# A change to a kernel

A Trainium2 kernel in Tile for eight cores. Each change is traced through the code before it is run; then its result is given, and at the end why.

## The inputs

From the reference program:

~~~python
kernel_name = 'mk_adaln_d1_jaxref_r8_604416'
~~~

The reference program's inputs, by name, type and shape, before any split over the cores:

~~~text
L0_attn_x: bfloat16 [32, 256, 128]
L0_attn_w_qkv: bfloat16 [384, 128]
L0_attn_b_qkv: bfloat16 [384]
L0_attn_w1_write: bfloat16 [64, 128]
L0_attn_w2_write: bfloat16 [64, 128]
L0_attn_w1_read: bfloat16 [64, 128]
L0_attn_w2_read: bfloat16 [64, 128]
L0_attn_w_out: bfloat16 [128, 128]
L0_attn_b_out: bfloat16 [128]
L0_attn_decay_logits: bfloat16 [16]
L0_attn_bias_scale: bfloat16 [16]
L0_ffn_Wg: bfloat16 [128, 8]
L0_ffn_W1: bfloat16 [8, 128, 256]
L0_ffn_W2: bfloat16 [8, 128, 256]
L0_ffn_W3: bfloat16 [8, 256, 128]
L0_c: bfloat16 [32, 128]
L0_wmod: bfloat16 [128, 768]
~~~

## The kernel

This version passes the check below.

~~~python
from concourse import mybir
import concourse.bass as bass
A = mybir.AluOpType
AF = mybir.ActivationFunctionType
AX = mybir.AxisListType
F = mybir.dt.float32
BF = mybir.dt.bfloat16
HF = mybir.dt.float16
SH = ("core_a", "core_b", "hbm")
def input_shard_spec():
    return {"L0_attn_x": (SH, None, None), "L0_c": (SH, None)}
def bcast(ap, axis, n):
    ap = ap.unsqueeze(axis)
    shape = list(ap.shape)
    shape[axis] = n
    return ap.to_broadcast(shape)
def kernel(tc, ins, outs):
    nc = tc.nc
    V, S, G, T = nc.vector, nc.scalar, nc.gpsimd, nc.tensor
    NB = 4
    x_d = ins["L0_attn_x"]
    out_v = outs[0].rearrange("(r b) (p n) d -> b p r (n d)", r=8, n=2)
    from contextlib import ExitStack
    with ExitStack() as es:
        cp = es.enter_context(tc.sbuf_pool(name="const", bufs=1))
        wk = es.enter_context(tc.sbuf_pool(name="work", bufs=2))
        big = es.enter_context(tc.sbuf_pool(name="big", bufs=3))
        dr = es.enter_context(tc.tile_pool(name="dram", bufs=1, space=bass.MemoryType.DRAM))
        ET = mybir.EngineType
        ms = es.enter_context(ExitStack())
        ms.enter_context(tc.manual_schedule(engines={ET.PE, ET.Activation, ET.DVE, ET.Pool, ET.SP}))
        x = cp.tile([128, NB, 2, 128], BF, name="x")
        def load_x(eng, b0, b1):
            eng.dma_start(out=x[:, b0:b1].rearrange("p b n d -> p b (n d)"), in_=x_d[b0:b1].rearrange("b (p n) d -> p b (n d)", n=2))
        c_sb = cp.tile([4, 128], BF, name="c_sb")
        wmod = cp.tile([128, 768], BF, name="wmod")
        wraw = cp.tile([128, 5, 128], BF, name="wraw")
        load_x(nc.sync, 0, 1)
        S.dma_start(out=c_sb[:], in_=ins["L0_c"][:, :])
        S.dma_start(out=wmod[:], in_=ins["L0_wmod"][:, :])
        S.preload_act_table_set("natural_log_exp_and_others")
        G.dma_start(out=wraw[:, 0:3, :], in_=ins["L0_attn_w_qkv"].rearrange("(s p) d -> p s d", p=128))
        for i, nm in enumerate(["w1_read", "w2_read", "w1_write", "w2_write"]):
            nc.sync.dma_start(out=wraw[64 * (i % 2):64 * (i % 2) + 64, 3 + i // 2, :], in_=ins["L0_attn_" + nm][:, :])
        bq = cp.tile([128, 384], BF, name="bq")
        V.memset(bq[:], 0.0)
        nc.sync.dma_start(out=bq[0:1, :], in_=ins["L0_attn_b_qkv"][:].unsqueeze(0))
        dl = cp.tile([128, 2, 16], BF, name="dl")
        nc.sync.dma_start(out=dl[:, 0, :], in_=ins["L0_attn_decay_logits"][:].partition_broadcast(128))
        nc.sync.dma_start(out=dl[:, 1, :], in_=ins["L0_attn_bias_scale"][:].partition_broadcast(128))
        load_x(nc.sync, 1, 4)
        woT = cp.tile([128, 128], BF, name="woT")
        nc.sync.dma_start_transpose(woT[:].unsqueeze(1), ins["L0_attn_w_out"][:, :])
        bout = cp.tile([1, 128], BF, name="bout")
        wg = cp.tile([128, 8], BF, name="wg")
        w1 = cp.tile([128, 8, 256], BF, name="w1")
        w2 = cp.tile([128, 8, 256], BF, name="w2")
        w3 = cp.tile([128, 8, 2, 128], BF, name="w3")
        gbo = cp.tile([128, NB, 128], HF, name="gbo")
        tieb = cp.tile([128, 8], F, name="tieb")
        mhalf = cp.tile([128, 2], F, name="mhalf")
        euler = cp.tile([128, 2], F, name="euler")
        nc.sync.dma_start(out=bout[:], in_=ins["L0_attn_b_out"][:].unsqueeze(0))
        nc.sync.dma_start(out=wg[:], in_=ins["L0_ffn_Wg"][:, :])
        nc.sync.dma_start(out=w3[:].rearrange("p e k d -> p (e k) d"), in_=ins["L0_ffn_W3"].rearrange("e (k p) d -> p (e k) d", p=128))
        ident = cp.tile([128, 128], BF, name="ident")
        G.memset(ident[:].bitcast(F), 0.0)
        G.affine_select(ident[:], ident[:], pattern=[[1, 128]], compare_op=A.not_equal, fill=1.0, base=0, channel_multiplier=-1)
        epst = cp.tile([128, 1], F, name="epst")
        V.memset(epst[:], 1e-5)
        onesb = cp.tile([128, 1], BF, name="onesb")
        V.memset(onesb[:], 1.0)
        row0 = cp.tile([128, 128], HF, name="row0")
        V.memset(row0[:], 0.0)
        V.memset(row0[0:1, :], 1.0)
        hT = [cp.tile([128, 257], HF, name=f"hT{b}") for b in range(NB)]
        for b in range(NB):
            V.memset(hT[b][:, 0:1], 0.0)
        identh = cp.tile([128, 128], HF, name="identh")
        K2 = [cp.tile([128, 8, 128], BF, name=f"K2_{i}") for i in range(2)]
        x1 = [cp.tile([128, 2, 128], F, name=f"x1_{b}") for b in range(NB)]
        h2T = [cp.tile([128, 256], HF, name=f"h2T{b}") for b in range(NB)]
        hw = [cp.tile([128, 8, 256], BF, name=f"hw{b}") for b in range(NB)]
        ys = [cp.tile([128, 256], BF, name=f"ys{b}") for b in range(NB)]
        ev = [cp.tile([128, 8, 256], BF, name=f"ev{b}") for b in range(NB)]
        WB = [cp.tile([128, 8, 256], BF, name=f"wb{i}") for i in range(2)]
        gab = cp.tile([128, NB, 2, 128], F, name="gab")
        wo = cp.tile([128, NB, 128], HF, name="wo")
        mod = cp.tile([128, 6, 4], F, name="mod")
        wqkvT = cp.tile([128, 384], BF, name="wqkvT")
        wl = cp.tile([128, 2, 2, 6, 16], BF, name="wl")
        fac = cp.tile([128, 2, 2, 16], F, name="fac")
        wmf = cp.tile([128, 2, 128], F, name="wmf")
        scT = cp.tile([128, 4], F, name="scT")
        scb = cp.tile([128, 4], BF, name="scb")
        rcs = cp.tile([128, NB + 1, 32], F, name="rcs")
        oki = cp.tile([1, 1], mybir.dt.int32, name="oki")
        with tc.psum_pool(name="psU", bufs=1) as pu, tc.psum_pool(name="psA", bufs=1) as ps:
            def mt(shape, dt, name, tag="p"):
                return ps.tile(shape, dt, name=name, tag=tag, bufs={"p": 2, "z": 1}[tag])
            def stats(src, mv, n):
                st = wk.tile([128, n, 6], F, name="st", bufs=3)
                for i in range(n):
                    V.bn_stats(st[:, i, :], src[:, i, :])
                for i in range(n):
                    V.bn_aggr(mv[:, i, :], st[:, i, :])
            xn = [cp.tile([128, 2, 128], HF, name=f"xn{b}") for b in range(NB)]
            mv1 = cp.tile([128, NB, 2, 2], F, name="mv1")
            rs1 = cp.tile([128, NB, 2], F, name="rs1")
            nm1 = cp.tile([128, NB, 2], F, name="nm1")
            def norm1(b0, b1, E):
                for b in range(b0, b1):
                    stats(x[:, b], mv1[:, b], 2)
                rs, nm = rs1[:, b0:b1].rearrange("p b n -> p (b n)"), nm1[:, b0:b1].rearrange("p b n -> p (b n)")
                mv = mv1[:, b0:b1].rearrange("p b n s -> p (b n) s")
                if b0:
                    yield
                S.activation(rs, mv[:, :, 1], AF.Ln, bias=epst[:])
                S.activation(rs, rs, AF.Exp, scale=-0.5)
                yield
                V.scalar_tensor_tensor(nm, mv[:, :, 0], -1.0, rs, op0=A.mult, op1=A.mult)
                for b in range(b0, b1):
                    for n in range(2):
                        E.tensor_scalar(xn[b][:, n, :], x[:, b, n, :], rs1[:, b, n:n + 1], nm1[:, b, n:n + 1], op0=A.mult, op1=A.add)
                yield
            ctp = mt([128, 4], BF, "ctp")
            T.transpose(ctp[:], c_sb[:], ident[0:4, 0:4])
            ce = cp.tile([128, 4], F, name="ce")
            S.activation(ce[:], ctp[:], AF.Exp, scale=-1.0)
            n0 = norm1(0, 1, V)
            next(n0)
            V.tensor_scalar_add(ce[:], ce[:], 1.0)
            V.reciprocal(ce[:], ce[:])
            V.tensor_tensor(scb[:], ctp[:], ce[:], op=A.mult)
            V.tensor_tensor(scT[:], ctp[:], ce[:], op=A.mult)
            next(n0)
            mp = mt([128, 6, 4], F, "mp", "z")
            for j in (0, 1, 3, 4):
                T.matmul(mp[:, j, :], lhsT=wmod[:, j * 128:(j + 1) * 128], rhs=scb[:], start=True, stop=True)
            tl = mt([128, 2, 128], BF, "tl")
            for i in range(2):
                T.transpose(tl[:, i, :], wraw[:, 3 + i, :], ident[:])
            mpv = mp[:].rearrange("p (a j) b -> p a j b", a=2)
            mov = mod[:].rearrange("p (a j) b -> p a j b", a=2)
            V.tensor_copy(mov[:, :, 0, :], mpv[:, :, 0, :])
            V.tensor_scalar_add(mov[:, :, 1, :], mpv[:, :, 1, :], 1.0)
            for rw in range(2):
                src = tl[:, rw, :].rearrange("p (w h c) -> p w c h", w=2, c=4)
                for w in range(2):
                    (S.copy if rw else V.tensor_copy)(wl[:, rw, w, 0:4, :], src[:, w])
                    (S.copy if rw else V.tensor_copy)(wl[:, rw, w, 4:6, :], src[:, w, 1:3, :])
            def w_qkv():
                tp = mt([128, 3, 128], BF, "tp", "z")
                for i in range(3):
                    T.transpose(tp[:, i, :], wraw[:, i, :], ident[:])
                S.mul(wqkvT[:, 0:128], tp[:, 0, :], 8 ** -0.5)
                S.copy(wqkvT[:, 128:384], tp[:, 1:3, :].rearrange("p a b -> p (a b)"))
            qtok = [cp.tile([128, 2, 2112], BF, name=f"qtok{i}") for i in range(2)]
            ktok = [cp.tile([128, 2, 8, 128], BF, name=f"ktok{i}") for i in range(2)]
            vtok = [cp.tile([128, 2, 16, 9], HF, name=f"vtok{b}") for b in range(NB)]
            msk = cp.tile([128, 2, 64], BF, name="msk")
            pos = cp.tile([128, 2], F, name="pos")
            G.iota(pos[:], pattern=[[128, 2]], base=-128, channel_multiplier=1, allow_small_or_imprecise_dtypes=True)
            def zero_tok(i):
                for kb in range(2):
                    G.memset(qtok[i][:, kb, 0:2048].rearrange("p (h x) -> p h x", x=128)[:, :, 0:64].bitcast(F), 0.0)
                    G.memset(ktok[i][:, kb, :, 0:64].bitcast(F), 0.0)
            def mask_tok(i, E, kbs=(0, 1)):
                cpy = S.copy if E is S else E.tensor_copy
                for kb in kbs:
                    cpy(qtok[i][:, kb, 0:2048].rearrange("p (h x) -> p h x", x=128)[:, :, 64:128], bcast(msk[:, 0], 1, 16))
                    cpy(ktok[i][:, kb, :, 64:128], bcast(msk[:, 1], 1, 8))
            G.memset(msk[:], 0.0)
            G.memset(msk[:, 1, 0:31], 1.0)
            G.affine_select(msk[:, 0, 0:31], msk[:, 0, 0:31], pattern=[[-4, 31]], compare_op=A.is_ge, fill=-1e36, base=-4, channel_multiplier=1)
            G.affine_select(msk[:, 1, 0:31], msk[:, 1, 0:31], pattern=[[-4, 31]], compare_op=A.is_ge, fill=0.0, base=-4, channel_multiplier=1)
            for j in range(4):
                G.affine_select(msk[:, 0, 31:63], msk[:, 0, 31:63], pattern=[[-4, 32]], compare_op=A.not_equal, fill=2.0 ** (-34 * (j - 2)), base=-j, channel_multiplier=1)
                G.affine_select(msk[:, 1, 31:63], msk[:, 1, 31:63], pattern=[[-4, 32]], compare_op=A.not_equal, fill=-2.0 ** (17 + 34 * (j - 2)), base=-j, channel_multiplier=1)
            zero_tok(0)
            for b in range(NB):
                G.memset(vtok[b][:, :, :, 8:9], 1.0)
            for i in range(2):
                G.memset(K2[i][64:128].rearrange("p i x -> p (i x)").bitcast(F), 0.0)
            lnd = cp.tile([128, 16], F, name="lnd")
            lnc = cp.tile([128, 16], F, name="lnc")
            arg = cp.tile([128, 2, 2, 16], F, name="arg")
            def decay():
                V.tensor_scalar_max(lnd[:], dl[:, 0, :], -40.0)
                S.activation(lnd[:], lnd[:], AF.Exp, scale=-1.0)
                S.activation(lnd[:], lnd[:], AF.Ln, bias=1.0)
                yield
                V.tensor_scalar_min(lnc[:], lnd[:], 0.51)
                yield
                for kb in range(2):
                    G.tensor_scalar(arg[:, kb, 0, :], lnc[:], pos[:, kb:kb + 1], -1.0, op0=A.mult, op1=A.mult)
                    G.tensor_scalar(arg[:, kb, 1, :], lnc[:], pos[:, kb:kb + 1], 1.0, op0=A.mult, op1=A.mult)
                S.activation(fac[:], arg[:], AF.Exp)
                yield
                V.tensor_tensor(fac[:, :, 0, :], fac[:, :, 0, :], bcast(dl[:, 1, :], 1, 2), op=A.mult)
                yield
            def guard_decay():
                G.tensor_scalar(rcs[:, NB, 0:16], lnd[:], 1e20 / 0.51, 1e-20, op0=A.mult, op1=A.add)
                G.tensor_copy(rcs[:, NB, 16:32], rcs[:, NB, 0:16])
            def late_setup():
                V.tensor_copy(identh[:], ident[:])
                G.memset(mhalf[:], -0.5)
                G.memset(euler[:], 2.718281828459045)
                G.iota(tieb[:], pattern=[[1, 8]], base=0, channel_multiplier=0, allow_small_or_imprecise_dtypes=True)
                G.tensor_scalar(tieb[:], tieb[:], -1e-6, 0.0, op0=A.mult, op1=A.add)
                G.memset(gbo[:].bitcast(F), 0.0)
                S.copy(wmf[:], wmod[:].rearrange("p (a j d) -> p a j d", a=2, j=3)[:, :, 2])
                yield
                gp = mt([4, 2, 128], F, "gp", "z")
                for i in range(2):
                    T.matmul(gp[:, i, :], lhsT=scT[:], rhs=wmf[:, i], start=True, stop=True)
                yield
                gm = cp.tile([4, 2, 128], F, name="gm")
                gs = cp.tile([4, 2, 128], F, name="gs")
                gv = cp.tile([4, 2, 128], F, name="gv")
                V.tensor_scalar(gs[:], gp[:], 0.0, 2.0, op0=A.is_ge, op1=A.mult)
                S.copy(gv[:], gp[:])
                V.scalar_tensor_tensor(gm[:], gv[:], -1.0, gv[:], op0=A.mult, op1=A.max)
                V.tensor_scalar_max(gm[:], gm[:], 0.25)
                V.scalar_tensor_tensor(gm[:], gs[:], -1.0, gm[:], op0=A.add, op1=A.mult)
                yield
                gd = dr.tile([4, 256], F, name="gd")
                G.dma_start(out=gd[:], in_=gm[:].rearrange("b a d -> b (a d)"))
                yield
                G.dma_start(out=gab[:].rearrange("p b a d -> p (b a d)"), in_=gd[:].rearrange("b x -> (b x)").partition_broadcast(128))
                for _ in range(3):
                    yield
                G.tensor_tensor(gbo[0:1], gab[0:1, :, 0, :], bcast(bout[:], 1, NB), op=A.mult)
                V.tensor_tensor(wo[:], gab[:, :, 0, :], bcast(woT[:], 1, NB), op=A.mult)
                yield
            res = {}
            def q_(v, o):
                return v[..., o:o + 8]
            def proj(b, kb, P, qkv, tag):
                cur = hT[b][:, 1 + 128 * kb:129 + 128 * kb]
                prv = hT[b][:, 128 * kb:128 + 128 * kb]
                pb = mt([128, 2, 6, 2, 16], F, "pb", tag)
                pbv = pb[:].rearrange("p w c r h -> p (w c) r h")
                T.matmul(pbv[:, :, 0, :], lhsT=cur, rhs=wl[:, 0].rearrange("p w c h -> p (w c h)"), start=True, stop=True)
                T.matmul(pbv[:, 6:12, 1, :], lhsT=cur, rhs=wl[:, 1, 1].rearrange("p c h -> p (c h)"), start=True, stop=True)
                T.matmul(pbv[:, 0:6, 1, :], lhsT=prv, rhs=wl[:, 1, 0].rearrange("p c h -> p (c h)"), start=True, stop=True)
                S.copy(P[:].rearrange("p w c k r h -> p (w c) k (r h)")[:, :, kb, :], pbv.rearrange("p w r h -> p w (r h)"))
                pa = mt([128, 384], F, "pa", tag)
                T.matmul(pa[:], lhsT=cur, rhs=wqkvT[:], start=True, stop=False)
                T.matmul(pa[:], lhsT=row0[:], rhs=bq[:], start=False, stop=True)
                if kb == 0:
                    V.tensor_copy(qkv[:, kb, :], pa[:])
                else:
                    S.copy(qkv[:, kb, :], pa[:])
            def phase_p(b):
                E = V
                xp = mt([128, 256], F, "xp")
                xpv = xp[:].rearrange("p (q n) -> p n q", n=2)
                for n in range(2):
                    T.matmul(xpv[:, n, :], lhsT=xn[b][:, n, :], rhs=ident[:], start=True, stop=True)
                if b == 0:
                    w_qkv()
                yield
                V.tensor_scalar(hT[b][:, 1:257], xp[:], mod[:, 1, b:b + 1], mod[:, 0, b:b + 1], op0=A.mult, op1=A.add)
                if b == 0:
                    V.tensor_scalar_mul(bq[0:1, 0:128], bq[0:1, 0:128], 8 ** -0.5)
                yield
                q, k, v = qtok[b % 2], ktok[b % 2], vtok[b]
                P = wk.tile([128, 2, 6, 2, 2, 16], BF, name="P")
                qkv = wk.tile([128, 2, 384], F, name="qkv")
                qv = q[:].rearrange("p k (w y) -> p k w y", w=2)[:, :, :, 0:1024].rearrange("p k w (i x) -> p k w i x", x=128)
                kv = k[:, :, :, 0:64].rearrange("p k i (w x) -> p k w i x", w=2)
                q5 = qkv[:, :, 0:128].rearrange("p k (w i e) -> p k w i e", w=2, e=8)
                k5 = qkv[:, :, 128:256].rearrange("p k (w i e) -> p k w i e", w=2, e=8)
                def split(kb, what="hl"):
                    cpy = S.copy if b == 0 and kb == 1 else G.tensor_copy
                    if "h" in what:
                        for w in range(2):
                            cpy(qv[:, kb, w, :, 0:16].rearrange("p i (r e) -> p i r e", r=2), bcast(q5[:, kb, w], 2, 2))
                            cpy(kv[:, kb, w].rearrange("p i (r e) -> p i r e", r=4)[:, :, 0:3:2, :], bcast(k5[:, kb, w], 2, 2))
                    if "l" not in what:
                        return
                    G.tensor_tensor(q_(qv[:, kb], 16), q5[:, kb], q_(qv[:, kb], 0), op=A.subtract)
                    G.tensor_tensor(q_(kv[:, kb], 8), k5[:, kb], q_(kv[:, kb], 0), op=A.subtract)
                for kb in range(2):
                    proj(b, kb, P, qkv, "p")
                    yield
                p1 = P[:, 0].rearrange("p c k r h -> p c (k r h)")
                p2 = P[:, 1].rearrange("p c k r h -> p c (k r h)")
                L = wk.tile([128, 6, 64], BF, name="L")
                Y = wk.tile([128, 6, 64], BF, name="Y")
                split(0)
                V.tensor_tensor(Y[:, 0:3], p1[:, 1:4], bcast(p2[:, 0], 1, 3), op=A.mult)
                V.tensor_tensor(Y[:, 3:6], p1[:, 3:6], p2[:, 2:5], op=A.mult)
                V.tensor_tensor(L[:, 0:3], bcast(p1[:, 0], 1, 3), p2[:, 1:4], op=A.mult)
                V.tensor_tensor(L[:, 3:6], p1[:, 2:5], p2[:, 3:6], op=A.mult)
                if b < 2:
                    yield
                V.tensor_tensor(L[:], L[:], Y[:], op=A.subtract)
                V.tensor_tensor(Y[:], L[:], L[:], op=A.mult)
                split(1, "hl" if b else "h")
                if b < 2:
                    yield
                if b == 0:
                    split(1, "l")
                ss = wk.tile([128, 64], F, name="ss")
                V.tensor_reduce(ss[:], Y[:].rearrange("p c m -> p m c"), axis=AX.X, op=A.add)
                V.tensor_scalar_max(ss[:], ss[:], 1e-24)
                yield
                S.activation(ss[:], ss[:], AF.Ln)
                S.activation(ss[:], ss[:], AF.Exp, scale=-0.5)
                qk = wk.tile([128, 2, 16, 8], F, name="qk")
                qf = qkv[:, :, 0:128].rearrange("p k (h e) -> p k h e", e=8)
                kf = qkv[:, :, 128:256].rearrange("p k (h e) -> p k h e", e=8)
                V.tensor_tensor(qk[:], qf, kf, op=A.mult)
                yield
                g = wk.tile([128, 2, 2, 16], F, name="g")
                V.tensor_tensor(g[:].rearrange("p k r h -> p (k r h)"), ss[:], fac[:].rearrange("p k r h -> p (k r h)"), op=A.mult)
                Lv = L[:].rearrange("p c (k r w i) -> p k r w i c", k=2, r=2, w=2)
                gv_ = g[:].rearrange("p k r (w i) -> p k r w i", w=2)
                Q = wk.tile([128, 2, 16, 128], BF, name="Q", bufs=3)
                K = wk.tile([128, 2, 8, 128], BF, name="K", bufs=3)
                vd = wk.tile([128, 32, 9], BF, name="vd")
                res[b] = (Q, K, vd)
                for kb in range(2):
                    V.tensor_tensor(kv[:, kb, :, :, 24:27], Lv[:, kb, 1, :, :, 3:6], bcast(gv_[:, kb, 1], 3, 3), op=A.mult)
                    V.tensor_tensor(kv[:, kb, :, :, 27:30], Lv[:, kb, 1, :, :, 0:3], bcast(gv_[:, kb, 1], 3, 3), op=A.mult)
                    V.tensor_tensor(qv[:, kb, :, :, 24:30], Lv[:, kb, 0], bcast(gv_[:, kb, 0], 3, 6), op=A.mult)
                nc.sync.dma_start_transpose(K[:, 0], k[:, 0].rearrange("p i x -> p (i x)"))
                nc.sync.dma_start_transpose(Q[:, 0, 0:8], q[:, 0, 0:1024])
                nc.sync.dma_start_transpose(Q[:, 0, 8:16], q[:, 0, 1024:2048])
                nc.sync.dma_start_transpose(Q[:, 1], q[:, 1, 0:2048])
                nc.sync.dma_start_transpose(K[:, 1], k[:, 1].rearrange("p i x -> p (i x)"))
                yield
                pd = wk.tile([128, 32], F, name="pd")
                V.tensor_reduce(pd[:], qk[:].rearrange("p k h e -> p (k h) e"), axis=AX.X, op=A.add)
                V.tensor_scalar(pd[:], pd[:], -80.0, 80.0, op0=A.max, op1=A.min)
                V.tensor_copy(v[:, :, :, 0:8], qkv[:, :, 256:384].rearrange("p k (h e) -> p k h e", e=8))
                yield
                S.activation(pd[:], pd[:], AF.Exp)
                yield
                G.tensor_tensor(vd[:], v[:].rearrange("p k h e -> p (k h) e"), bcast(pd[:], 2, 9), op=A.mult)
                yield
                V.tensor_copy(K2[b % 2][0:64], K[0:64, 0])
                yield
            TY = ((0, 0), (0, 1), (1, 1))
            su, pt = {}, {}
            def a_su(s):
                b, ty, h0 = s // 6, s % 6 // 2, 8 * (s % 2)
                Q, K, vd = res[b]
                kb, qb = TY[ty]
                ks = K2[b % 2] if ty == 1 else K[:, kb]
                u = su[s] = pu.tile([128, 8, 128], F, name="su", offset=4096 * (s % 2))
                for m in range(8):
                    T.matmul(u[:, m, :], lhsT=ks[:, m, :], rhs=Q[:, qb, h0 + m, :], start=m % 4 == 0, stop=m % 4 == 3, skip_group_check=True)
            def a_exp(s):
                p = pt[s] = big.tile([128, 8, 128], BF, name="pt", bufs=4)
                S.activation(p[:].rearrange("p m q -> p (m q)"), su.pop(s)[:].rearrange("p m q -> p (m q)"), AF.Exp)
            def a_pv(s):
                b, ty, h0 = s // 6, s % 6 // 2, 8 * (s % 2)
                kb, qb = TY[ty]
                if s % 6 == 0:
                    vd = res[b][2]
                    op = res[b, "op"] = ps.tile([128, 2, 16, 9], F, name="op", tag="op", bufs=1)
                    T.matmul(op[:].rearrange("p k h e -> p (k h e)"), lhsT=ident[:], rhs=vd[:].rearrange("p m e -> p (m e)"), start=True, stop=False, skip_group_check=True)
                op, p = res[b, "op"], pt.pop(s)
                for m in range(8):
                    T.matmul(op[:, qb, h0 + m, :], lhsT=p[:, m, :], rhs=vtok[b][:, kb, h0 + m, :], start=False, stop=s % 6 == 5 and m == 7, skip_group_check=True)
            def phase_z(b):
                op = res[b, "op"]
                om = op[:].rearrange("p k h e -> p (k h) e")
                rc = rcs[:, b]
                V.reciprocal(rc, om[:, :, 8])
                o = wk.tile([128, 2, 128], HF, name="o")
                V.tensor_tensor(o[:].rearrange("p k (h e) -> p (k h) e", e=8), om[:, :, 0:8], bcast(rc, 2, 8), op=A.mult)
                yield
                to = mt([128, 2, 128], HF, "to", "z")
                for kb in range(2):
                    T.transpose(to[:, kb, :], o[:, kb, :], identh[:])
                oT = wk.tile([128, 256], HF, name="oT")
                V.tensor_copy(oT[:], to[:].rearrange("p k t -> p (k t)"))
                yield
                wp = mt([128, 2, 128], F, "wp", "z")
                for n in range(2):
                    T.matmul(wp[:, n, :], lhsT=row0[:], rhs=gbo[:, b, :], start=True, stop=False)
                    T.matmul(wp[:, n, :], lhsT=oT[:].rearrange("p (q n) -> p n q", n=2)[:, n, :], rhs=wo[:, b, :], start=False, stop=True)
                V.tensor_tensor(x1[b][:], wp[:], x[:, b], op=A.add)
                mv = wk.tile([128, 2, 2], F, name="mv")
                rs = wk.tile([128, 2], F, name="rs")
                nm = wk.tile([128, 2], F, name="nm")
                stats(x1[b], mv, 2)
                yield
                if b < NB - 1:
                    S.activation(rs[:], mv[:, :, 1], AF.Ln, bias=epst[:])
                    S.activation(rs[:], rs[:], AF.Exp, scale=-0.5)
                else:
                    G.tensor_scalar(rs[:], mv[:, :, 1], 1.0, 1e-5, op0=A.mult, op1=A.add)
                    G.tensor_tensor(rs[:], rs[:], mhalf[:], op=A.pow)
                V.scalar_tensor_tensor(nm[:], mv[:, :, 0], -1.0, rs[:], op0=A.mult, op1=A.mult)
                xn2 = wk.tile([128, 2, 128], HF, name="xn2")
                for n in range(2):
                    V.tensor_scalar(xn2[:, n, :], x1[b][:, n, :], rs[:, n:n + 1], nm[:, n:n + 1], op0=A.mult, op1=A.add)
                yield
                th = mt([128, 2, 128], HF, "th", "z")
                for n in range(2):
                    T.transpose(th[:, n, :], xn2[:, n, :], identh[:])
                V.tensor_scalar(h2T[b][:], th[:].rearrange("p n t -> p (n t)"), mod[:, 4, b:b + 1], mod[:, 3, b:b + 1], op0=A.mult, op1=A.add)
                yield
                lp = mt([128, 2, 8], F, "lp", "z")
                for n in range(2):
                    T.matmul(lp[:, n, :], lhsT=h2T[b][:, 128 * n:128 * n + 128], rhs=wg[:], start=True, stop=True)
                lg = wk.tile([128, 2, 8], F, name="lg")
                V.tensor_tensor(lg[:], lp[:], bcast(tieb[:], 1, 2), op=A.add)
                mx = wk.tile([128, 2, 8], F, name="mx")
                for n in range(2):
                    V.max(mx[:, n, :], lg[:, n, :])
                ed = wk.tile([128, 2], F, name="ed")
                V.tensor_tensor(ed[:], mx[:, :, 1], mx[:, :, 0], op=A.subtract)
                yield
                if b < NB - 1:
                    S.activation(ed[:], ed[:], AF.Exp)
                else:
                    G.tensor_tensor(ed[:], euler[:], ed[:], op=A.pow)
                k1 = wk.tile([128, 2, 8], F, name="k1")
                k2 = wk.tile([128, 2, 8], F, name="k2")
                V.tensor_tensor(k2[:], lg[:], mx[:, :, 1:2].to_broadcast([128, 2, 8]), op=A.is_ge)
                V.tensor_tensor(k1[:], lg[:], mx[:, :, 0:1].to_broadcast([128, 2, 8]), op=A.is_ge)
                wt = wk.tile([128, 3, 2], F, name="wt")
                V.tensor_scalar_add(wt[:, 0], ed[:], 1.0)
                V.reciprocal(wt[:, 0], wt[:, 0])
                V.tensor_tensor(wt[:, 1], ed[:], wt[:, 0], op=A.mult)
                V.tensor_tensor(wt[:, 2], wt[:, 0], wt[:, 1], op=A.subtract)
                cw = wk.tile([128, 2, 8], BF, name="cw")
                V.tensor_tensor(k2[:], k2[:], bcast(wt[:, 1], 2, 8), op=A.mult)
                V.tensor_tensor(k1[:], k1[:], bcast(wt[:, 2], 2, 8), op=A.mult)
                V.tensor_tensor(cw[:], k1[:], k2[:], op=A.add)
                yield
                tcw = mt([8, 2, 128], BF, "tcw", "z")
                for n in range(2):
                    T.transpose(tcw[:, n, :], cw[:, n, :], ident[:])
                cwT = wk.tile([8, 256], BF, name="cwT")
                V.tensor_copy(cwT[:], tcw[:].rearrange("p n t -> p (n t)"))
                cd = dr.tile([8, 256], BF, name=f"cd{b}")
                nc.sync.dma_start(out=cd[:], in_=cwT[:])
                for _ in range(3):
                    yield
                wb = WB[b % 2]
                nc.sync.dma_start(out=wb[:].rearrange("p e t -> p (e t)"), in_=cd[:].rearrange("e t -> (e t)").partition_broadcast(128))
                res[b, "wb"] = wb
                if b < NB - 1:
                    for _ in range(4):
                        yield
                    scale_h(b)
                    yield
            def scale_h(b):
                G.tensor_tensor(hw[b][:], res[b, "wb"][:], bcast(h2T[b][:], 1, 8), op=A.mult)
            M, U = {}, {}
            H = [[cp.tile([128, 2, 256], BF, name=f"{nm}{i}") for nm in ("silu", "hh")] for i in range(3)]
            def m_uv(j):
                if j < 2:
                    U[j] = pu.tile([128, 2, 256], F, name="u", offset=4096 * j), pu.tile([128, 2, 256], F, name="v", offset=4096 * j + 2048)
                uv(j, *U[j % 2])
            def uv(j, u, v):
                b, e = j // 8, j % 8
                for m in range(2):
                    T.matmul(u[:, m, :], lhsT=w1[:, e, 128 * m:128 * m + 128], rhs=h2T[b][:], start=True, stop=True)
                for m in range(2):
                    T.matmul(v[:, m, :], lhsT=w2[:, e, 128 * m:128 * m + 128], rhs=hw[b][:, e, :], start=True, stop=True)
            def m_act(j):
                act(*U[j % 2], *H[j % 3])
            def act(u, v, sl, hh):
                S.activation(sl[:], u[:], AF.Silu)
                V.tensor_tensor(hh[:], sl[:], v[:], op=A.mult)
            def m_y(j):
                b, e = j // 8, j % 8
                if j == 0:
                    M["y", b] = mt([128, 2, 128], F, "yp")
                mm_y(j, M["y", b % 2], H[j % 3][1])
            def mm_y(j, yp, hh):
                e = j % 8
                for m in range(2):
                    for n in range(2):
                        T.matmul(yp[:, n, :], lhsT=hh[:, m, 128 * n:128 * n + 128], rhs=w3[:, e, m, :], start=(e == 0 and n == 0 and m == 0), stop=(e == 7 and m == 1), skip_group_check=True)
            def m_out(b):
                yt = wk.tile([128, 2, 128], F, name="yt")
                V.tensor_tensor(yt[:], M["y", b % 2][:], bcast(gab[:, b, 1, :], 1, 2), op=A.mult)
                (V if b == NB - 1 else G).tensor_tensor(ys[b][:].rearrange("p (n d) -> p n d", n=2), yt[:], x1[b][:], op=A.add)
            def m_slot(j, last):
                if j + 1 <= last:
                    m_uv(j + 1)
                if j >= 1:
                    m_y(j - 1)
                if j <= last:
                    m_act(j)
                if j % 8 == 0 and j:
                    m_out(j // 8 - 1)
            def fallback():
                with tc.sbuf_pool(name="fb", bufs=1) as fp:
                    dm = fp.tile([128, 256], F, name="dm")
                    past = fp.tile([128, 256], F, name="past")
                    neg = fp.tile([128, 256], F, name="neg")
                    G.iota(dm[:], pattern=[[-1, 256]], base=128, channel_multiplier=1, allow_small_or_imprecise_dtypes=True)
                    V.tensor_scalar(past[:], dm[:], 0.0, None, op0=A.is_gt)
                    V.tensor_scalar(neg[:], dm[:], 0.0, -1e30, op0=A.is_lt, op1=A.mult)
                    V.tensor_scalar_max(dm[:], dm[:], 0.0)
                    lf = fp.tile([128, 16], F, name="lf")
                    la = fp.tile([128, 16], F, name="la")
                    V.tensor_scalar_mul(lf[:], dl[:, 0, :], -1.0)
                    V.tensor_tensor(la[:], lf[:], dl[:, 0, :], op=A.max)
                    S.activation(la[:], la[:], AF.Exp, scale=-1.0)
                    S.activation(la[:], la[:], AF.Ln, bias=1.0)
                    V.scalar_tensor_tensor(lf[:], lf[:], 0.0, la[:], op0=A.max, op1=A.add)
                    zr = fp.tile([128, 288], BF, name="zr")
                    G.memset(zr[:], 0.0)
                    for i in range(2):
                        G.memset(qtok[i][:], 0.0)
                    G.memset(ktok[0][:], 0.0)
                    k = ktok[0]
                    qs, ql = [t_[:].rearrange("p k (w y) -> p k w y", w=2)[:, :, :, 0:1024].rearrange("p k w (i x) -> p k w i x", x=128) for t_ in qtok]
                    kv = k[:, :, :, 0:64].rearrange("p k i (w x) -> p k w i x", w=2)
                    for b in range(NB):
                        fb_attn(b, fp, dm, past, neg, lf, zr, qs, ql, kv)
                        for _ in phase_z(b):
                            pass
                    scale_h(NB - 1)
                    for j in range(8):
                        uv(j, *U[1])
                        act(*U[1], *H[j % 3])
                        if j < 7:
                            mm_y(j, M["y", 0], H[j % 3][1])
                    uv(8, *U[0])
            def fb_attn(b, fp, dm, past, neg, lf, zr, qs, ql, kv):
                P = wk.tile([128, 2, 6, 2, 2, 16], BF, name="P")
                qkv = wk.tile([128, 2, 384], F, name="qkv")
                q5 = qkv[:, :, 0:128].rearrange("p k (w i e) -> p k w i e", w=2, e=8)
                k5 = qkv[:, :, 128:256].rearrange("p k (w i e) -> p k w i e", w=2, e=8)
                for kb in range(2):
                    proj(b, kb, P, qkv, "z")
                    for r in range(2):
                        V.tensor_copy(q_(qs[:, kb], 8 * r), q5[:, kb])
                        V.tensor_copy(q_(kv[:, kb], 16 * r), k5[:, kb])
                    V.tensor_tensor(q_(qs[:, kb], 16), q5[:, kb], q_(qs[:, kb], 0), op=A.subtract)
                    V.tensor_tensor(q_(kv[:, kb], 8), k5[:, kb], q_(kv[:, kb], 0), op=A.subtract)
                p1 = P[:, 0].rearrange("p c k r h -> p c (k r h)")
                p2 = P[:, 1].rearrange("p c k r h -> p c (k r h)")
                L = wk.tile([128, 6, 64], BF, name="L")
                Y = wk.tile([128, 6, 64], BF, name="Y")
                V.tensor_tensor(Y[:, 0:3], p1[:, 1:4], bcast(p2[:, 0], 1, 3), op=A.mult)
                V.tensor_tensor(Y[:, 3:6], p1[:, 3:6], p2[:, 2:5], op=A.mult)
                V.tensor_tensor(L[:, 0:3], bcast(p1[:, 0], 1, 3), p2[:, 1:4], op=A.mult)
                V.tensor_tensor(L[:, 3:6], p1[:, 2:5], p2[:, 3:6], op=A.mult)
                V.tensor_tensor(L[:], L[:], Y[:], op=A.subtract)
                V.tensor_tensor(Y[:], L[:], L[:], op=A.mult)
                ss = wk.tile([128, 64], F, name="ss")
                V.tensor_reduce(ss[:], Y[:].rearrange("p c m -> p m c"), axis=AX.X, op=A.add)
                V.tensor_scalar_max(ss[:], ss[:], 1e-24)
                S.activation(ss[:], ss[:], AF.Ln)
                S.activation(ss[:], ss[:], AF.Exp, scale=-0.5)
                g4 = ss[:].rearrange("p (k r h) -> p k r h", k=2, r=2)
                V.tensor_tensor(g4[:, :, 0, :], g4[:, :, 0, :], bcast(dl[:, 1, :], 1, 2), op=A.mult)
                Lv = L[:].rearrange("p c (k r w i) -> p k r w i c", k=2, r=2, w=2)
                gv_ = g4.rearrange("p k r (w i) -> p k r w i", w=2)
                for kb in range(2):
                    V.tensor_tensor(kv[:, kb, :, :, 24:27], Lv[:, kb, 1, :, :, 3:6], bcast(gv_[:, kb, 1], 3, 3), op=A.mult)
                    V.tensor_tensor(kv[:, kb, :, :, 27:30], Lv[:, kb, 1, :, :, 0:3], bcast(gv_[:, kb, 1], 3, 3), op=A.mult)
                    V.tensor_tensor(ql[:, kb, :, :, 24:30], Lv[:, kb, 0], bcast(gv_[:, kb, 0], 3, 6), op=A.mult)
                QS = wk.tile([128, 2, 16, 128], BF, name="Q", bufs=3)
                QL = wk.tile([128, 2, 16, 128], BF, name="Q", bufs=3)
                K = wk.tile([128, 2, 8, 128], BF, name="K", bufs=3)
                for kb in range(2):
                    for dst, t_, w in ((K, ktok[0][:, kb].rearrange("p i x -> p (i x)"), 0), (QS, qtok[0][:, kb], 0), (QS, qtok[0][:, kb], 1), (QL, qtok[1][:, kb], 0), (QL, qtok[1][:, kb], 1)):
                        tz = mt([128, 8, 128], BF, "tz", "z")
                        for i in range(8):
                            T.transpose(tz[:, i, :], t_[:, 1024 * w + 128 * i:1024 * w + 128 * i + 128], ident[:])
                        V.tensor_copy(dst[:, kb, 8 * w:8 * w + 8, :], tz[:])
                op = res[b, "op"] = ps.tile([128, 2, 16, 9], F, name="op", tag="op", bufs=1)
                T.matmul(op[:].rearrange("p k h e -> p (k h e)"), lhsT=ident[:], rhs=zr[:], start=True, stop=False, skip_group_check=True)
                for qb in range(2):
                    j0 = 128 - 128 * qb
                    for h0 in range(0, 16, 2):
                        sd, si = U[1]
                        for m in range(2):
                            for kb in range(qb + 1):
                                j = j0 + 128 * kb
                                T.matmul(sd[:, m, j:j + 128], lhsT=QS[:, qb, h0 + m, :], rhs=K[:, kb, (h0 + m) % 8, :], start=True, stop=True)
                                T.matmul(si[:, m, j:j + 128], lhsT=QL[:, qb, h0 + m, :], rhs=K[:, kb, (h0 + m) % 8, :], start=True, stop=True)
                        W = fp.tile([128, 2, 256], F, name="W")
                        lt = fp.tile([128, 2, 256], F, name="lt")
                        pr = fp.tile([128, 2, 256], BF, name="pr")
                        mx = fp.tile([128, 2], F, name="mxf")
                        n = 256 - j0
                        for m in range(2):
                            V.tensor_scalar(W[:, m, j0:], dm[:, j0:], lf[:, h0 + m:h0 + m + 1], None, op0=A.mult)
                        S.activation(W[:, :, j0:], W[:, :, j0:], AF.Exp, scale=-1.0)
                        V.tensor_tensor(W[:, :, j0:], W[:, :, j0:], bcast(past[:, j0:], 1, 2), op=A.mult)
                        V.tensor_tensor(lt[:, :, j0:], W[:, :, j0:], si[:, :, j0:], op=A.mult)
                        V.tensor_tensor(lt[:, :, j0:], lt[:, :, j0:], sd[:, :, j0:], op=A.add)
                        V.tensor_tensor(lt[:, :, j0:], lt[:, :, j0:], bcast(neg[:, j0:], 1, 2), op=A.add)
                        V.tensor_reduce(mx[:], lt[:, :, j0:], axis=AX.X, op=A.max)
                        V.tensor_tensor(lt[:, :, j0:], lt[:, :, j0:], bcast(mx[:], 2, n), op=A.subtract)
                        S.activation(pr[:, :, j0:], lt[:, :, j0:], AF.Exp)
                        tz = mt([128, 2, 2, 128], BF, "tz", "z")
                        pT = fp.tile([128, 2, 2, 128], BF, name="pT")
                        for m in range(2):
                            for kb in range(qb + 1):
                                T.transpose(tz[:, m, kb, :], pr[:, m, j0 + 128 * kb:j0 + 128 * kb + 128], ident[:])
                        V.tensor_copy(pT[:, :, 0:qb + 1, :], tz[:, :, 0:qb + 1, :])
                        for m in range(2):
                            for kb in range(qb + 1):
                                T.matmul(op[:, qb, h0 + m, :], lhsT=pT[:, m, kb, :], rhs=vtok[b][:, kb, h0 + m, :], start=False, stop=qb == 1 and h0 == 14 and m == 1 and kb == 1, skip_group_check=True)
            bg = []
            def advance(g_):
                if next(g_, 0) == 0:
                    bg.remove(g_)
            def step():
                for g_ in list(bg):
                    advance(g_)
            ET = mybir.EngineType
            start = {0: [phase_p(2)], 3: [norm1(3, 4, G)], 6: [phase_z(0)], 7: [phase_p(3)], 12: [phase_z(1)], 18: [phase_z(2)], 24: [phase_z(3)]}
            p0, p1 = phase_p(0), phase_p(1)
            dec, n1, n2 = decay(), norm1(1, 2, G), norm1(2, 3, G)
            ls = late_setup()
            zero_tok(1)
            def run(*items):
                for g_ in items:
                    if isinstance(g_, tuple):
                        g_[0](*g_[1:])
                    else:
                        next(g_)
            run(p0, p0, (mask_tok, 0, V), p0, p0, dec, n1, p0, p0, n1, dec, dec, p0, n1, p0, dec, p1, p0, (mask_tok, 1, S, (0,)), p1, p0, p1, p0, p0, n2, ls,
                (mask_tok, 1, S, (1,)), p1, n2, p1, (a_su, 0), n2, p1, ls)
            pre = {0: (p0, p1, p1), 1: (p1, ls)}
            bg += [p1, ls]
            for t in range(25):
                if t < 23:
                    a_su(t + 1)
                if t >= 1:
                    a_pv(t - 1)
                if t < 24:
                    a_exp(t)
                bg[0:0] = start.get(t, [])
                if t in pre:
                    run(*pre[t])
                for g_ in list(bg):
                    if t not in pre or g_ not in (p1, ls):
                        advance(g_)
                if t == 9:
                    guard_decay()
                if t == 12:
                    nc.sync.dma_start(out=w1[:], in_=ins["L0_ffn_W1"].rearrange("e d h -> d e h"))
                    nc.sync.dma_start(out=w2[:], in_=ins["L0_ffn_W2"].rearrange("e d h -> d e h"))
            def guard_count():
                yield
                yield
                cl = wk.tile([128, NB + 1, 32], F, name="cl", bufs=1)
                okt = wk.tile([128, NB + 1, 32], BF, name="okt", bufs=1)
                V.tensor_scalar(cl[:], rcs[:], 1e-34, 1e20, op0=A.max, op1=A.min)
                V.tensor_tensor(okt[:], cl[:], rcs[:], op=A.is_equal)
                yield
                cnt = ps.tile([1, (NB + 1) * 32], F, name="cnt", tag="op", bufs=1)
                T.matmul(cnt[:], lhsT=onesb[:], rhs=okt[:].rearrange("p b h -> p (b h)"), start=True, stop=True)
                cs = wk.tile([1, 1], F, name="cs")
                V.tensor_reduce(cs[:], cnt[:], axis=AX.X, op=A.add)
                V.tensor_scalar(oki[:], cs[:], -1.0, float(128 * (NB + 1) * 32), op0=A.mult, op1=A.add)
                yield
            bg.append(guard_count())
            m_uv(0)
            M["y", 1] = mt([128, 2, 128], F, "yp")
            for j in range(8):
                m_slot(j, 8)
                step()
            while bg:
                step()
            bad = nc.values_load(oki[:], min_val=0, max_val=128 * (NB + 1) * 32)
            ms.close()
            with tc.collective(replica_groups=[list(range(8))], shared_outs=[e[:] for e in ev], sems=NB) as cc:
                def send(b):
                    cc.remote_dma_broadcast_einops(ev[b][:], ys[b][:], remote_sem=cc.sems[b], repeat="R p f -> S p R f")
                def rest(redo):
                    if redo:
                        fallback()
                    for j in range(8, 33):
                        m_slot(j, 31)
                        if j % 8 == 0:
                            send(j // 8 - 1)
                        if j == 8 and not redo:
                            scale_h(NB - 1)
                at_if = dict(M)
                with tc.If(bad != 0, preferred_fallthrough_block=False) as cmp:
                    with tc.manual_schedule(engines={ET.PE, ET.Activation, ET.DVE}):
                        rest(True)
                M.clear()
                M.update(at_if)
                with cmp.Else():
                    with tc.manual_schedule(engines={ET.PE, ET.Activation, ET.DVE}):
                        rest(False)
                for b in range(NB):
                    cc.wait_inc(cc.sems[b], 16, acquire=[ev[b][:]])
                    nc.sync.dma_start(out=out_v[b], in_=ev[b][:])
~~~

## The check

Each version is built for the chip and then run in the instruction-level simulator with its race detector on. The run must end, and the outputs must be finite and agree with the reference within bounds. A version can fail by a data race, a semaphore race, a deadlock, NaN or inf, wrong values, a read of memory that it has not written, or a refusal by the build. The simulator fills memory that was never written with NaN and refuses most reads of bytes that still belong to an earlier tile. Tile gives a tile its slot at its first write; tiles of one tag take their slots in the order in which the code first writes them, while other ready work may be reordered; a deadlock over slots is found when the kernel is built.

## Change 1, to the kernel above

~~~diff
--- before.py
+++ after.py
@@ -97,7 +97,7 @@
         oki = cp.tile([1, 1], mybir.dt.int32, name="oki")
         with tc.psum_pool(name="psU", bufs=1) as pu, tc.psum_pool(name="psA", bufs=1) as ps:
             def mt(shape, dt, name, tag="p"):
-                return ps.tile(shape, dt, name=name, tag=tag, bufs={"p": 2, "z": 1}[tag])
+                return ps.tile(shape, dt, name=name, tag=tag, bufs={"p": 2, "z": 1, "op": 1}[tag])
             def stats(src, mv, n):
                 st = wk.tile([128, n, 6], F, name="st", bufs=3)
                 for i in range(n):
@@ -367,6 +367,7 @@
                 for m in range(8):
                     T.matmul(op[:, qb, h0 + m, :], lhsT=p[:, m, :], rhs=vtok[b][:, kb, h0 + m, :], start=False, stop=s % 6 == 5 and m == 7, skip_group_check=True)
             def phase_z(b):
+                f = b == NB - 1
                 op = res[b, "op"]
                 om = op[:].rearrange("p k h e -> p (k h) e")
                 rc = rcs[:, b]
@@ -374,16 +375,20 @@
                 o = wk.tile([128, 2, 128], HF, name="o")
                 V.tensor_tensor(o[:].rearrange("p k (h e) -> p (k h) e", e=8), om[:, :, 0:8], bcast(rc, 2, 8), op=A.mult)
                 yield
-                to = mt([128, 2, 128], HF, "to", "z")
+                to = mt([128, 2, 128], HF, "to", "op" if f else "z")
                 for kb in range(2):
                     T.transpose(to[:, kb, :], o[:, kb, :], identh[:])
+                if f:
+                    yield
                 oT = wk.tile([128, 256], HF, name="oT")
                 V.tensor_copy(oT[:], to[:].rearrange("p k t -> p (k t)"))
                 yield
-                wp = mt([128, 2, 128], F, "wp", "z")
+                wp = mt([128, 2, 128], F, "wp", "op" if f else "z")
                 for n in range(2):
                     T.matmul(wp[:, n, :], lhsT=row0[:], rhs=gbo[:, b, :], start=True, stop=False)
                     T.matmul(wp[:, n, :], lhsT=oT[:].rearrange("p (q n) -> p n q", n=2)[:, n, :], rhs=wo[:, b, :], start=False, stop=True)
+                if f:
+                    yield
                 V.tensor_tensor(x1[b][:], wp[:], x[:, b], op=A.add)
                 mv = wk.tile([128, 2, 2], F, name="mv")
                 rs = wk.tile([128, 2], F, name="rs")
@@ -396,19 +401,24 @@
                 else:
                     G.tensor_scalar(rs[:], mv[:, :, 1], 1.0, 1e-5, op0=A.mult, op1=A.add)
                     G.tensor_tensor(rs[:], rs[:], mhalf[:], op=A.pow)
+                    yield
                 V.scalar_tensor_tensor(nm[:], mv[:, :, 0], -1.0, rs[:], op0=A.mult, op1=A.mult)
                 xn2 = wk.tile([128, 2, 128], HF, name="xn2")
                 for n in range(2):
                     V.tensor_scalar(xn2[:, n, :], x1[b][:, n, :], rs[:, n:n + 1], nm[:, n:n + 1], op0=A.mult, op1=A.add)
                 yield
-                th = mt([128, 2, 128], HF, "th", "z")
+                th = mt([128, 2, 128], HF, "th", "op" if f else "z")
                 for n in range(2):
                     T.transpose(th[:, n, :], xn2[:, n, :], identh[:])
+                if f:
+                    yield
                 V.tensor_scalar(h2T[b][:], th[:].rearrange("p n t -> p (n t)"), mod[:, 4, b:b + 1], mod[:, 3, b:b + 1], op0=A.mult, op1=A.add)
                 yield
-                lp = mt([128, 2, 8], F, "lp", "z")
+                lp = mt([128, 2, 8], F, "lp", "op" if f else "z")
                 for n in range(2):
                     T.matmul(lp[:, n, :], lhsT=h2T[b][:, 128 * n:128 * n + 128], rhs=wg[:], start=True, stop=True)
+                if f:
+                    yield
                 lg = wk.tile([128, 2, 8], F, name="lg")
                 V.tensor_tensor(lg[:], lp[:], bcast(tieb[:], 1, 2), op=A.add)
                 mx = wk.tile([128, 2, 8], F, name="mx")
@@ -421,6 +431,7 @@
                     S.activation(ed[:], ed[:], AF.Exp)
                 else:
                     G.tensor_tensor(ed[:], euler[:], ed[:], op=A.pow)
+                    yield
                 k1 = wk.tile([128, 2, 8], F, name="k1")
                 k2 = wk.tile([128, 2, 8], F, name="k2")
                 V.tensor_tensor(k2[:], lg[:], mx[:, :, 1:2].to_broadcast([128, 2, 8]), op=A.is_ge)
@@ -435,9 +446,14 @@
                 V.tensor_tensor(k1[:], k1[:], bcast(wt[:, 2], 2, 8), op=A.mult)
                 V.tensor_tensor(cw[:], k1[:], k2[:], op=A.add)
                 yield
-                tcw = mt([8, 2, 128], BF, "tcw", "z")
+                if not f:
+                    yield
+                    yield
+                tcw = mt([8, 2, 128], BF, "tcw", "op" if f else "z")
                 for n in range(2):
                     T.transpose(tcw[:, n, :], cw[:, n, :], ident[:])
+                if f:
+                    yield
                 cwT = wk.tile([8, 256], BF, name="cwT")
                 V.tensor_copy(cwT[:], tcw[:].rearrange("p n t -> p (n t)"))
                 cd = dr.tile([8, 256], BF, name=f"cd{b}")
@@ -455,6 +471,7 @@
             def scale_h(b):
                 G.tensor_tensor(hw[b][:], res[b, "wb"][:], bcast(h2T[b][:], 1, 8), op=A.mult)
             M, U = {}, {}
+            J = 12
             H = [[cp.tile([128, 2, 256], BF, name=f"{nm}{i}") for nm in ("silu", "hh")] for i in range(3)]
             def m_uv(j):
                 if j < 2:
@@ -523,12 +540,14 @@
                         for _ in phase_z(b):
                             pass
                     scale_h(NB - 1)
-                    for j in range(8):
+                    for j in range(J):
                         uv(j, *U[1])
                         act(*U[1], *H[j % 3])
-                        if j < 7:
-                            mm_y(j, M["y", 0], H[j % 3][1])
-                    uv(8, *U[0])
+                        if j < J - 1:
+                            mm_y(j, M["y", j // 8 % 2], H[j % 3][1])
+                            if j % 8 == 7:
+                                m_out(j // 8)
+                    uv(J, *U[0])
             def fb_attn(b, fp, dm, past, neg, lf, zr, qs, ql, kv):
                 P = wk.tile([128, 2, 6, 2, 2, 16], BF, name="P")
                 qkv = wk.tile([128, 2, 384], F, name="qkv")
@@ -657,7 +676,7 @@
                 V.tensor_scalar(cl[:], rcs[:], 1e-34, 1e20, op0=A.max, op1=A.min)
                 V.tensor_tensor(okt[:], cl[:], rcs[:], op=A.is_equal)
                 yield
-                cnt = ps.tile([1, (NB + 1) * 32], F, name="cnt", tag="op", bufs=1)
+                cnt = mt([1, (NB + 1) * 32], F, "cnt", "z")
                 T.matmul(cnt[:], lhsT=onesb[:], rhs=okt[:].rearrange("p b h -> p (b h)"), start=True, stop=True)
                 cs = wk.tile([1, 1], F, name="cs")
                 V.tensor_reduce(cs[:], cnt[:], axis=AX.X, op=A.add)
@@ -666,8 +685,8 @@
             bg.append(guard_count())
             m_uv(0)
             M["y", 1] = mt([128, 2, 128], F, "yp")
-            for j in range(8):
-                m_slot(j, 8)
+            for j in range(J):
+                m_slot(j, J)
                 step()
             while bg:
                 step()
@@ -679,12 +698,13 @@
                 def rest(redo):
                     if redo:
                         fallback()
-                    for j in range(8, 33):
+                    send(0)
+                    if not redo:
+                        scale_h(NB - 1)
+                    for j in range(J, 33):
                         m_slot(j, 31)
                         if j % 8 == 0:
                             send(j // 8 - 1)
-                        if j == 8 and not redo:
-                            scale_h(NB - 1)
                 at_if = dict(M)
                 with tc.If(bad != 0, preferred_fallthrough_block=False) as cmp:
                     with tc.manual_schedule(engines={ET.PE, ET.Activation, ET.DVE}):
~~~

### Trace

1. Hunks in order.
 - `mt` gains `"op": 1`.
 - `phase_z` gains `f`. For b=3 the tiles `to`, `wp`, `th`, `lp`, `tcw` move from tag `z` to tag `op`, and yields split producer from consumer. For b<3 there are two extra yields before `tcw`.
 - `J = 12`.
 - `fallback` replays j=0..11, calls `m_out(0)`, and ends with `uv(J, *U[0])`.
 - `cnt` moves from tag `op` to tag `z`.
 - The main loop runs j=0..11 with `m_slot(j, J)`.
 - `rest` sends 0 first, then `scale_h(3)` if not redo, then loops j=12..32.

2. PSUM space. `psU` covers offsets 0..8191, which is four banks. `psA` has p 2, z 1 and op 1, four more. The attention `op` tile is 2·16·9·4 = 1152 B, `wp` is 1024 B and `cnt` is 640 B. Each fits in one 2 KiB bank, so the total stays at eight.

3. Does `to` of b=3 take the `op` slot while the attention `op` is still read? At t=24 `a_pv(23)` is emitted, then `phase_z(3)` makes advance 1: `V.reciprocal(rc, om[:, :, 8])` and the multiply into `o`, the only readers of that tile. `to` is first written in advance 2, in the step after `m_slot(0)`. No `a_pv` follows. The slot is free once two earlier DVE instructions complete, and Tile puts the wait on the PE.

4. Advances of `phase_z(3)`:
 - 1 `o`, 2 `to`, 3 `oT`, 4 `wp`, 5 `x1` and stats, 6 `rs` on G, 7 `xn2`, 8 `th`, 9 `h2T`.
 - 10 `lp`, 11 `ed`, 12 the G pow, 13 `cw`, 14 `tcw`, 15 `cwT` and `cd`, 18 `wb`.
 - Each `op` tile is read one advance after its write, and the next `op` tile is written one advance later still. PE never needs a slot whose reader sits later in the text, so one slot does not close a cycle.
 - j=0..11 give advances 2 to 13; `while bg` finishes 14 to 18. `res[3, "wb"]` therefore exists before `rest` calls `scale_h(NB - 1)`.

5. Can `cnt` in `z` meet a live tile of `phase_z(2)`? That generator starts at t=18, so t=24 is advance 7. `tcw` is written and copied in advance 10 (j=2). `guard_count` yields twice, makes `okt` at j=2 and `cnt` at j=3, reading it in the same advance. For b<3 there is no yield between a `z` write and its read. `V.tensor_reduce(cs[:], cnt[:], ...)` ends its use. The two never overlap out of order.

6. Does `okt` read finished `rcs`? Column block 3 is written at t=24 and block 4 by `guard_decay()` at t=9; the read is at j=2. All 128·5·32 entries are written beforehand.

7. Two extra yields for b<3 push `scale_h`. Its call falls in advance 17: nine yields before `tcw`, three after, four before the call.
 - b=0 from t=6: t=22, before `m_uv(0)`.
 - b=1 from t=12: advance 13 at t=24, so 17 is at j=3. `hw[1]` is first read by `m_uv(8)` in `m_slot(7)`.
 - b=2 from t=18: j=9. `hw[2]` is first read by uv 16 in `rest`.
 All writes precede their reads in the text.

8. `WB[b % 2]` is shared. The b=2 load into `WB[0]` is in advance 13 (j=5), after `scale_h(0)` at t=22. The b=3 load into `WB[1]` is in advance 18, after `scale_h(1)` at j=3. The reader comes first both times, and Tile's WAR wait covers completion.

9. Work tiles with two slots. `cw` of b=2 is written at t=24, while `cw` of b=0 was last read at advance 10, t=15. `cw` of b=3 is written at j=11, long after b=1's read at t=21. The `rs` and `ed` values held across the new yields are likewise still the current tile, because no phase starts after b=3.

10. The MoE main loop.
 - j=0: uv 1, act 0. j=1: uv 2, `m_y(0)` allocates `M["y", 0]`.
 - j=8: uv 9, `m_y(7)`, act 8, `m_out(0)` after all eight experts.
 - j=9: `m_y(8)` writes `M["y", 1]` with start at e=0. It was allocated before the loop and takes the second `p` slot.
 - j=11: uv 12 into `U[0]`, `m_y(10)`, act 11 from `U[1]` into `H[2]`.
 The `rest` loop at j=12 does uv 13 into `U[1]`, `m_y(11)` from `H[2]`, act 12 from `U[0]`. No expert is skipped or counted twice.

11. G order in the main part: `m_out(0)` at j=8 waits for `yt` from DVE, which waits for `m_y(7)`. The G pow at j=10 comes later and waits for `ed` from j=9. None of these producers waits on a later G instruction. `gab` and `x1[0]` were written during the attention loop.

12. Fallback replay. For j=0..10 `mm_y` uses `M["y", j // 8 % 2]`, so 0 then 1. After j=7, `m_out(0)` rewrites `ys[0]`. j=11 leaves `H[2]` for `m_y(11)`, and `uv(12, *U[0])` feeds act 12. e=0 has `start` on the first write only, which clears the bank's bits. The Trainium skill's PSUM page says a matmul without that flag overwrites where the bit is clear, so the stale partial sums of the first attempt vanish, including the e=8..10 part in `M["y", 1]`.
 Replayed `phase_z(3)` uses `op` after `fb_attn(3)` is done with it, with reads in step 3's order. `scale_h(3)` is called once in each branch: by `fallback` or by `rest`.

13. Sends. `send(0)` reads `ys[0]`, written in main at j=8 or anew in the fallback, before the send either way. Loop values 16, 24 and 32 do `m_out(1)`, `m_out(2)`, `m_out(3)` and then sends 1, 2, 3. Each branch makes exactly four sends, one per `cc.sems[b]`, matching four `wait_inc` of 16. `ev` has no other writer.

14. Dictionary state. `at_if = dict(M)` is taken after both `yp` tiles exist; the Else restores it. The new `m_out` in the fallback allocates one more `yt` there, with two slots and a reader immediately after.

15. Operand rules: GpSimd gets no new PSUM operand; `m_out` reads PSUM through DVE, and G adds `yt` and `x1` from SBUF. Transposes keep their dtypes, HF or BF, in tiles of the same shape.

16. Weighing: no fault was found. The riskiest new access is `to` of b=3 in the attention `op` bank, closed by the `o` multiply in advance 1 being that tile's last reader. The next is the moved batch-1 boundary, closed by `uv(J, *U[0])` and `H[2]`. The forecast is that the version will pass.

Verdict before the run: it passes the check (chance of passing: 89 in 100).

### Result

The version passed the check.

## Why change 1 passed

A near version deadlocked:

~~~text
concourse.bass_interp.DeadlockException: Deadlock detected!
Tile tcw_1386 (needed by I-1387, InstMatmult from kernel.py::454) is waiting for a slot of tag 'z' of pool 'psA' (bufs=1); all of that tag's slots are held by wp_1381.
If the tiles on a line above must be live at the same time, raise bufs= for their tag or give some of them another tag.
Core 0, ins I-1388, InstMatmult from kernel.py::454 deadlocked waiting for instruction I-1387, InstMatmult from kernel.py::454 to start in instruction I-1388
Core 0, ins I-1390, InstTensorCopy from kernel.py::458 deadlocked waiting for instruction I-1387, InstMatmult from kernel.py::454 to complete in instruction I-1390
[cut]
~~~

From that version to this one (the hunks that bear on the fault; 5 others are left out):

~~~diff
--- before.py
+++ after.py
@@ -98,5 +98,5 @@
         with tc.psum_pool(name="psU", bufs=1) as pu, tc.psum_pool(name="psA", bufs=1) as ps:
             def mt(shape, dt, name, tag="p"):
-                return ps.tile(shape, dt, name=name, tag=tag, bufs={"p": 2, "z": 1}[tag])
+                return ps.tile(shape, dt, name=name, tag=tag, bufs={"p": 2, "z": 1, "op": 1}[tag])
             def stats(src, mv, n):
                 st = wk.tile([128, n, 6], F, name="st", bufs=3)
@@ -384,5 +384,5 @@
                 V.tensor_copy(oT[:], to[:].rearrange("p k t -> p (k t)"))
                 yield
-                wp = mt([128, 2, 128], F, "wp", "z")
+                wp = mt([128, 2, 128], F, "wp", "op" if f else "z")
                 for n in range(2):
                     T.matmul(wp[:, n, :], lhsT=row0[:], rhs=gbo[:, b, :], start=True, stop=False)
~~~

Tiles of one tag get their slots in the order in which the code first writes them, and tag `z` of pool `psA` has one slot. The new `if f: yield` lines leave each PSUM tile of b=3 written in one advance and read in a later one.

At j=2, `phase_z(3)` runs before `phase_z(2)`, because `bg[0:0] = start.get(t, [])` puts it in front. Its advance 4 writes `wp`. In the same step, advance 10 of `phase_z(2)` writes `tcw` and copies it. The DVE read of `wp`, `V.tensor_tensor(x1[b][:], wp[:], ...)`, comes only at j=3.

In the near version both tiles were tagged `z`. The message says `tcw_1386` waits for the slot held by `wp_1381`, and I-1390 (a TensorCopy) waits for I-1387. In the code the read that frees `wp` stands behind that copy, and DVE is under `manual_schedule`; the cut message does not print this link.

Here `"op" if f else "z"` on `wp` keeps `z` free, and `"op": 1` in `mt` makes the tag usable. The attention `op` tile's last readers are in advance 1, before `to` takes that slot. Before the change, b=3 wrote and read each `z` tile within one advance, which protected it. The rule comes from the message and the code. Neither shows that `cnt` had to leave `op`: that variant was not run.

On a chip. No chip run of this version is shown, and a pass in the simulator leaves that open.

The trace in hindsight. The forecast was right. Steps 4 and 5 decided it: b=3's split tiles use `op`, and the `z` tiles of b<3 and `cnt` are read in the advance that writes them. The trace never named the meeting of b=3's `wp` with b=2's `tcw` at j=2. Step 4 is false in "the next `op` tile is written one advance later still": `wp` is read in advance 5 and `th` written in 8, `lp` is read in 11 and `tcw` written in 14. Step 12 is false in "the e=8..10 part": those are j=8..10, experts e=0..2. The pass settles the doubts over the shared slots of `op` and `z` in the build. No step rested on left-out lines.

To carry over. When a yield is put between the write and the read of a tile with a one-slot tag, list what every other interleaved generator writes under that tag in that gap, in the order in which the list advances them.
